# A change to a kernel

A Trainium2 kernel in raw Bass. Each change is traced through the code before it is run; then its result is given, and at the end why.

## The inputs

From the reference program:

~~~python
kernel_name = 'mk_metaformer_d1_conv_nchw256_r4_a75ec5'
_drawn_inputs = setup_inputs
def setup_inputs(seed: int=0):
    np.random.seed(seed)
    _w = jnp.asarray
    def _rec_inputs():
        import jax
        import jax.numpy as jnp
        _gk = jax.random.key(seed)
        x = 7.22e-05 + 1 * jax.random.normal(jax.random.fold_in(_gk, 1), (8, 64, 16, 16), jnp.float32)
        return x
    x = _rec_inputs()
    def _L0_conv_setup():
        import jax, jax.numpy as jnp
        import numpy as np
        key = jax.random.key(seed)
        ks = jax.random.split(key, 7)
        B, C, H, W = (8, 64, 16, 16)
        Ck, Cv, Co = (32, 32, 64)
        s = lambda fan_in: 1.0 / np.sqrt(fan_in)
        return {'x': jax.random.normal(ks[0], (B, C, H, W), dtype=jnp.float32), 'w_kq': jax.random.normal(ks[1], (Ck, C), dtype=jnp.float32) * s(C), 'b_kq': jax.random.normal(ks[2], (Ck,), dtype=jnp.float32) * s(C), 'w_v': jax.random.normal(ks[3], (Cv, C), dtype=jnp.float32) * s(C), 'b_v': jax.random.normal(ks[4], (Cv,), dtype=jnp.float32) * s(C), 'w_o': jax.random.normal(ks[5], (Co, Cv), dtype=jnp.float32) * s(Cv), 'b_o': jax.random.normal(ks[6], (Co,), dtype=jnp.float32) * s(Cv)}
    _L0_conv_all = _L0_conv_setup()
    _L0_conv_in = {k: v for k, v in _L0_conv_all.items() if k in ('w_kq', 'b_kq', 'w_v', 'b_v', 'w_o', 'b_o')}
    del _L0_conv_all
    def _L0_ffn_setup():
        import jax, jax.numpy as jnp
        import numpy as np
        N_EXPERTS = 8
        TOP_K = 2
        key = jax.random.key(seed)
        ks = jax.random.split(key, 5)
        B, T, C, E, H = (8, 512, 64, 8, 682)
        scale = 1.0 / np.sqrt(C)
        return {'x': jax.random.normal(ks[0], (B, T, C), dtype=jnp.float32), 'router_w': jax.random.normal(ks[1], (E, C), dtype=jnp.float32) * scale, 'w1': jax.random.normal(ks[2], (E, H, C), dtype=jnp.float32) * scale, 'w2': jax.random.normal(ks[3], (E, C, H), dtype=jnp.float32) * (1.0 / np.sqrt(H)), 'w3': jax.random.normal(ks[4], (E, H, C), dtype=jnp.float32) * scale}
    _L0_ffn_all = _L0_ffn_setup()
    _L0_ffn_in = {k: v for k, v in _L0_ffn_all.items() if k in ('router_w', 'w1', 'w2', 'w3')}
    del _L0_ffn_all
    return {'x': x, 'L0_conv_w_kq': _L0_conv_in['w_kq'], 'L0_conv_b_kq': _L0_conv_in['b_kq'], 'L0_conv_w_v': _L0_conv_in['w_v'], 'L0_conv_b_v': _L0_conv_in['b_v'], 'L0_conv_w_o': _L0_conv_in['w_o'], 'L0_conv_b_o': _L0_conv_in['b_o'], 'L0_ffn_router_w': _L0_ffn_in['router_w'], 'L0_ffn_w1': _L0_ffn_in['w1'], 'L0_ffn_w2': _L0_ffn_in['w2'], 'L0_ffn_w3': _L0_ffn_in['w3']}
def setup_inputs(seed=0):
    import zlib
    import numpy as np
    out = dict(_drawn_inputs(seed))
    spreads = {}
    factors = {'L0_conv_b_kq': 4.796}
    for name, (base, spread) in spreads.items():
        noise = np.random.default_rng([zlib.crc32(name.encode()), seed]).standard_normal(out[name].shape)
        drawn = base * np.exp(spread * noise) if base else spread * noise
        out[name] = jnp.asarray(drawn.astype(out[name].dtype))
    for name, factor in factors.items():
        out[name] = (out[name] * factor).astype(out[name].dtype)
    return out
~~~

## The kernel

This version passes the check below. Parts that the changes do not touch are left out, as marked.

~~~python
from contextlib import ExitStack
import concourse.bass as bass
from concourse import mybir
F32 = mybir.dt.float32
BF16 = mybir.dt.bfloat16
I32 = mybir.dt.int32
U32 = mybir.dt.uint32
ALU = mybir.AluOpType
ACT = mybir.ActivationFunctionType
AX = mybir.AxisListType
B, C, N = 8, 64, 256
CK = 32
E, H = 8, 682
K_TOP = 2
P = 128
TILES = B * N // P
BLK = 512
TPB = N // P
QUARTERS = 4
EPS = (1e-6, 1e-5)
GROUPS = ((0, 2), (2, 4), (4, 8), (8, 12), (12, 16))
GROUP_OF = (0, 1, 2, 2, 3, 3, 4, 4)
# ... lines 23 to 33 stand in the diff
OPENED = (0, 8, 16, NS)
# ... lines 35 to 53 stand in the diff
        def sb(name, shape, dt=F32):
# ... lines 55 to 61 stand in the diff
        before = sb("before", [P, P], BF16)
        ones = sb("ones", [P, P], BF16)
        carry = sb("carry", [P, B + 1, E], BF16)
        order = sb("order", [P, E])
# ... lines 66 to 68 left out
        slot_at = sb("slot_at", [P, NS])
        slot_no = sb("slot_no", [P, 1])
        zeros = sb("zeros", [P, ZW])
        y_row = sb("y_row", [P, NS], I32)
        weights = sb("weights", [P, WSLOTS, WW])
# ... lines 74 to 119 left out
        passed = sb("passed", [P, NS, E - 1])
        starts = sb("starts", [P, NS, E - 1])
        owner = sb("owner", [P, NS])
        first = sb("first", [P, NS])
        of_owner = sb("of_owner", [P, NS, E])
        starts_e = sb("starts_e", [P, NS, E])
        owned = sb("owned", [P, NS])
        row_at = sb("row_at", [P, NS])
# ... lines 128 to 140 stand in the diff
        result = sb("result", [P, B, P])
        wk, wr_in, bk = proj[:, 0:CK], proj[:, CK:CK + E], proj[0:CK, CK + E:]
        wv_x, wo_x = vo[:, 0:C + 1], vo[:, C + 1:]
        x_loaded = [sem("x_loaded_first"), sem("x_loaded_rest")]
        consts_loaded = sem("consts_loaded")
        ident_zeroed, ident_made = sem("ident_zeroed"), sem("ident_made")
        center_made, rows_set = sem("center_made"), sem("rows_set")
        products_done, products_copied = sem("products_done"), sem("products_copied")
        bias_logits_done, wu_ready = sem("bias_logits_done"), sem("wu_ready")
        ones_made, tables_made = sem("ones_made"), sem("tables_made")
        zeros_made, xs_cleared = sem("zeros_made"), sem("xs_cleared")
        dve_step = sem("dve_step")
        moments_ready, variance_ready = sem("moments_ready"), sem("variance_ready")
        rstd_ready, scale_ready = sem("rstd_ready"), sem("scale_ready")
        xn_ready = sem("xn_ready")
        xT_done, xT_ready = sem("xT_done"), sem("xT_ready")
        kq_done, kq_ready = sem("kq_done"), sem("kq_ready")
        u_done, u_ready = sem("u_done"), sem("u_ready")
        x_logits_ready = sem("x_logits_ready")
        sim_done, max_ready, probs_ready = sem("sim_done"), sem("max_ready"), sem("probs_ready")
        probsT_done, probsT_ready = sem("probsT_done"), sem("probsT_ready")
        attn_done, sum_inverted, t_ready = sem("attn_done"), sem("sum_inverted"), sem("t_ready")
        moments_t_ready, tn_ready = sem("moments_t_ready"), sem("tn_ready")
        chosen_ready, taken_ready = sem("chosen_ready"), sem("taken_ready")
        rank_done, rank_read, pos_ready = sem("rank_done"), sem("rank_read"), sem("pos_ready")
        carry_ready, counts_ready = sem("carry_ready"), sem("counts_ready")
        dispatched = [sem(f"dispatched{p}") for p in range(PHASES)]
        variance_t_ready, rstd_t_ready = sem("variance_t_ready"), sem("rstd_t_ready")
        shifted, exponents, gates_ready = sem("shifted"), sem("exponents"), sem("gates_ready")
# ... lines 170 to 176 stand in the diff
        y_copied, y_turned, y_out_ready = sem("y_copied"), sem("y_turned"), sem("y_out_ready")
        y_scattered = [sem(f"y_scattered{i}") for i in range(RING)]
        y_loaded = [sem(f"y_loaded{q}") for q in range(QUARTERS)]
        y_weighted, summed = sem("y_weighted"), sem("summed")
        result_turned, result_ready = sem("result_turned"), sem("result_ready")
# ... lines 182 to 209 stand in the diff
        def store(engine, q, h):
            engine.wait_ge(result_ready, q + 1)
            engine.dma_start(out[:, images(q), P * h:P * (h + 1)],
                             result[C * h:C * (h + 1), images(q), :]).then_inc(stored, 16)
        block = ctx.enter_context(nc.Block())
        @block.sync
        def _(sp):
            early = (slice(0, 4), slice(4, TILES))
            sp.dma_start(x_sb[:, early[0], E:], x_tok[:, early[0], :]).then_inc(x_loaded[0], 16)
            sp.dma_start(vo[0:CK, :], value_output).then_inc(consts_loaded, 16)
            sp.dma_start(vo[CK:CK + 1, C + 1:], b_o).then_inc(consts_loaded, 16)
            sp.dma_start(proj[:], projections).then_inc(consts_loaded, 16)
            sp.dma_start(x_sb[:, early[1], E:], x_tok[:, early[1], :]).then_inc(x_loaded[1], 16)
            sp.wait_ge(zeros_made, 1)
            for q in range(QUARTERS):
                part = xs[E * CAP // QUARTERS * q:E * CAP // QUARTERS * (q + 1), :]
# ... lines 226 to 264 stand in the diff
            all_scattered(sp)
            for q in range(0, QUARTERS, 2):
                load_results(sp, q)
            for q in range(QUARTERS):
                store(sp, q, 0)
            sp.wait_ge(stored, 16 * 2 * QUARTERS)
        @block.gpsimd
        def _(pool):
            def count_up(dst, pattern, start, per_partition):
# ... lines 274 to 289 left out
            def scatter_row(n):
                b, at = divmod(n, TPB * K_TOP)
                if at == 0:
                    pool.wait_ge(pos_ready, b + 1)
                    pool.wait_ge(tn_ready, b + 1)
                    if b == 0:
                        pool.wait_ge(xs_cleared, 16 * QUARTERS)
                nc.gpsimd.indirect_dma_start(
# ... lines 298 to 304 stand in the diff
                nc.gpsimd.indirect_dma_start(
                    ys, bass.IndirectOffsetOnAxis(ap=y_row[:, j:j + 1], axis=0),
                    y_out[:, i % RING, h, :], None).then_inc(y_scattered[i % RING], 16)
            nc.gpsimd.memset(ident[:], 0.0).then_inc(ident_zeroed, 1)
            nc.gpsimd.memset(zeros[:], 0.0).then_inc(zeros_made, 1)
            nc.gpsimd.memset(neg_half[:], -0.5).then_inc(ident_made, 1)
            pool.wait_ge(ident_zeroed, 1)
            nc.gpsimd.affine_select(out=ident[:], in_=ident[:], compare_op=ALU.not_equal, fill=1.0, base=0,
                                    pattern=[[-1, P]], channel_multiplier=1).then_inc(ident_made, 1)
            pool.wait_ge(ident_made, 2)
# ... lines 315 to 320 stand in the diff
            inverse_deviation(2)
            pool.wait_ge(ones_made, 2)
            nc.gpsimd.affine_select(out=before[:], in_=ones[:], compare_op=ALU.is_gt, fill=0.0, base=0,
                                    pattern=[[1, P]], channel_multiplier=-1).then_inc(tables_made, 1)
            count_up(xrows[:].bitcast(I32)[:, :, :, ID], [[K_TOP, TILES], [1, K_TOP]], 0, TILES * K_TOP)
            count_up(base[:], [[CAP, E]], 0, 0)
            count_up(steps_sub[:], [[SUB, MOST]], SUB, 0)
            inverse_deviation(3)
            for p in range(PHASES):
                count_up(slot_at[:, OPENED[p]:OPENED[p + 1]], [[SUB, OPENED[p + 1] - OPENED[p]]], 0, 0)
            count_up(slot_no[:], [[1, 1]], 0, 1)
            count_up(y_row[:], [[SUB, NS]], PARK, 1)
            nc.gpsimd.affine_select(out=upto[:], in_=upto[:], compare_op=ALU.is_ge, fill=0.0, base=0,
                                    pattern=[[1, E], [-1, E]], channel_multiplier=0).then_inc(tables_made, 1)
# ... lines 335 to 359 stand in the diff
            def normalise(b):
                act.wait_ge(scale_ready, 2 * (GROUP_OF[b] + 1))
                for t in range(TPB * b, TPB * (b + 1)):
                    ins = nc.scalar.activation(xn[:, t, :], x_sb[:, t, E:], ACT.Identity,
                                               bias=shift_x[:, t:t + 1], scale=rstd[:, t:t + 1])
                ins.then_inc(xn_ready, 1)
            def xT_copy(b):
# ... lines 367 to 369 left out
                nc.scalar.copy(xT[0:C, b % 2, :], T_BANK[0:C, 0:N]).then_inc(xT_ready, 1)
# ... lines 371 to 410 left out
            for b in range(B):
# ... lines 412 to 415 left out
                if b + 1 < B:
                    probsT_copy(b + 1)
                if b + 2 < B:
                    exponentials(b + 2)
                if b + 3 == B:
                    nc.scalar.preload_act_table(ACT.Silu)
                if b + 4 < B:
                    normalise(b + 4)
            def columns(i):
# ... lines 425 to 456 stand in the diff
            all_scattered(act)
            for q in range(1, QUARTERS, 2):
                load_results(act, q)
            for q in range(QUARTERS):
# ... lines 461 to 463 left out
                nc.scalar.copy(result[:, images(q), :], bank[q][:, 0:N].rearrange("p (b n) -> p b n", n=P)
# ... lines 465 to 468 left out
        def _(dve):
            steps = [0]
            def chain(ins):
                steps[0] += 1
                ins.then_inc(dve_step, 1)
                dve.wait_ge(dve_step, steps[0])
            def x_statistics(g):
                for t in range(*GROUPS[g]):
                    ins = nc.vector.bn_stats(parts[:, 0, t, :], x_sb[:, t, E:])
                chain(ins)
                for t in range(*GROUPS[g]):
                    ins = nc.vector.bn_aggr(moments[:, t, :], parts[:, 0, t, :])
                ins.then_inc(moments_ready, 1)
            def scales(g):
                part = slice(*GROUPS[g])
                dve.wait_ge(rstd_ready, g + 1)
                nc.vector.scalar_tensor_tensor(out=shift_x[:, part], in0=moments[:, part, 0], scalar=-1.0, in1=rstd[:, part],
                                               op0=ALU.mult, op1=ALU.mult).then_inc(scale_ready, 1)
                nc.vector.tensor_tensor(std[:, part], variance[:, part], rstd[:, part], ALU.mult).then_inc(scale_ready, 1)
            def x_logits(b):
                dve.wait_ge(u_ready, b + 1)
                dve.wait_ge(scale_ready, 2 * (GROUP_OF[b] + 1))
                nc.vector.tensor_tensor(x_sb[:, tiles(b), 0:E], u_sb[:, tiles(b), TX + 1:],
                                        std[:, tiles(b)].unsqueeze(2).to_broadcast([P, TPB, E]),
                                        ALU.mult).then_inc(x_logits_ready, 1)
# ... lines 494 to 497 left out
            def residual(b):
# ... lines 499 to 503 left out
                for i in range(TPB):
                    ins = nc.vector.scalar_tensor_tensor(out=rows[:, TPB * b + i, 0:TX], in0=o[:, i, 0:TX],
                                                         scalar=inv_sum[:, b, i:i + 1], in1=x_sb[:, TPB * b + i, :],
                                                         op0=ALU.mult, op1=ALU.add)
                ins.then_inc(t_ready, 1)
            def choose(b):
                dve.wait_ge(t_ready, b + 1)
                if b == 0:
                    dve.wait_ge(tables_made, TABLES)
                for t in range(TPB * b, TPB * (b + 1)):
                    ins = nc.vector.max(out=sorted8[:, t, :], in_=rows[:, t, 0:E])
                chain(ins)
                for t in range(TPB * b, TPB * (b + 1)):
                    ins = nc.vector.max_index(out=index8[:, t, :], in_max=sorted8[:, t, :], in_values=rows[:, t, 0:E])
# ... lines 518 to 526 left out
            def t_statistics(b):
                for t in range(TPB * b, TPB * (b + 1)):
                    ins = nc.vector.bn_stats(parts[:, 1, t, :], rows[:, t, E:TX])
                chain(ins)
                for t in range(TPB * b, TPB * (b + 1)):
                    ins = nc.vector.bn_aggr(moments_t[:, t, :], parts[:, 1, t, :])
                ins.then_inc(moments_t_ready, 1)
            def normalise_t(b):
# ... lines 535 to 537 left out
                for t in range(TPB * b, TPB * (b + 1)):
                    ins = nc.vector.tensor_scalar(xrows[:, t, :, 0:C], rows[:, t:t + 1, E:TX].to_broadcast([P, K_TOP, C]),
                                                  moments_t[:, t, 0:1], rstd_t[:, t:t + 1], ALU.subtract, ALU.mult)
                ins.then_inc(tn_ready, 1)
# ... lines 542 to 549 left out
            def positions(b):
                dve.wait_ge(rank_done, b + 1)
                rank = RANK_BANK[:, 0:TPB * E].rearrange("p (t e) -> p t e", e=E)
# ... lines 553 to 556 left out
                nc.vector.tensor_tensor(place[:, b % 2, :, :, :], chosen[:, tiles(b), :, :],
                                        rank.unsqueeze(2).to_broadcast([P, TPB, K_TOP, E]),
                                        ALU.mult).then_inc(rank_read, 1)
# ... lines 560 to 563 left out
            def subtiles_of_experts(p):
                dve.wait_ge(counts_ready, p + 1)
                last = p == PHASES - 1
                dims = [P, E, MOST]
                chain(nc.vector.scalar_tensor_tensor(out=over[:], in0=taken_by[:, p, :].unsqueeze(2).to_broadcast(dims),
                                                     scalar=float(SUB - 1) if last else 0.0,
                                                     in1=steps_sub[:].unsqueeze(1).to_broadcast(dims),
                                                     op0=ALU.add, op1=ALU.is_ge))
                chain(nc.vector.tensor_reduce(full[:], over[:], AX.X, ALU.add))
                if p > 0:
                    chain(nc.vector.tensor_tensor(full[:], full[:], used[:, p - 1, :], ALU.subtract))
                chain(nc.vector.tensor_tensor(upto_full[:], upto[:], full[:].unsqueeze(1).to_broadcast([P, E, E]),
                                              ALU.mult))
                chain(nc.vector.tensor_reduce(ends[:], upto_full[:], AX.X, ALU.add))
            def owners_of_slots(p):
                own = slice(OPENED[p], OPENED[p + 1])
# ... lines 580 to 585 left out
                nc.vector.tensor_copy(table[:, 0, own], owner[:, own]).then_inc(dve_step, 1)
# ... lines 587 to 590 left out
            def rows_of_slots(p):
                own = slice(OPENED[p], OPENED[p + 1])
                n = OPENED[p + 1] - OPENED[p]
                all_e = [P, n, E]
                if p == 0:
                    nc.vector.scalar_tensor_tensor(out=table[:, 1, own], in0=owner[:, own], scalar=float(CAP),
                                                   in1=row_at[:, own], op0=ALU.mult, op1=ALU.add).then_inc(table_ready, 1)
# ... lines 598 to 608 left out
            def used_up(p):
                chain(nc.vector.tensor_scalar(given[:], ends[:], float(OPENED[p + 1] - OPENED[p]), None, ALU.min))
                before_ = slice(0, E - 1)
                if p == 0:
                    chain(nc.vector.tensor_copy(used[:, p, :], given[:]))
                else:
                    chain(nc.vector.tensor_tensor(used[:, p, :], used[:, p - 1, :], given[:], ALU.add))
                chain(nc.vector.tensor_tensor(used[:, p, 1:], used[:, p, 1:], given[:, before_], ALU.subtract))
            def occupancy(p):
                own = slice(OPENED[p], OPENED[p + 1])
# ... lines 619 to 633 left out
            def weigh():
# ... lines 635 to 640 left out
                nc.vector.tensor_tensor(gates[:], expo[:, :, 0:K_TOP], share[:].unsqueeze(2).to_broadcast([P, TILES, K_TOP]),
                                        ALU.mult).then_inc(gates_ready, 1)
# ... lines 643 to 648 left out
            nc.vector.tensor_scalar(center[:], ident[0:C, 0:C], 1.0 / C, None, ALU.subtract).then_inc(center_made, 1)
# ... lines 650 to 653 left out
            nc.vector.tensor_copy(wuT[:], bank[0][0:C, 0:C + 1]).then_inc(products_copied, 1)
            nc.vector.tensor_copy(wr[:], bank[0][0:C, 2 * C:2 * C + E]).then_inc(products_copied, 1)
            nc.vector.tensor_copy(wu_x[0:C, TX + 1:], bank[0][0:C, 2 * C:2 * C + E]).then_inc(wu_ready, 1)
            nc.vector.tensor_copy(wu_x[:, E:TX], bank[0][0:C + 1, 3 * C:4 * C]).then_inc(wu_ready, 1)
            scales(0)
            dve.wait_ge(bias_logits_done, 1)
            nc.vector.tensor_copy(wu_x[:, 0:E], bank[1][0:C + 1, 0:E]).then_inc(wu_ready, 1)
# ... lines 661 to 668 left out
            x_logits(1)
            scales(3)
            x_statistics(4)
# ... lines 672 to 684 stand in the diff
                else:
                    dve.wait_ge(keep_ready, 1)
                    nc.vector.copy_predicated(y_row[:, own], keep[:, own], ids).then_inc(y_row_ready, 1)
            for b in range(B):
                residual(b)
                if b == B - 2:
                    pair_up(0)
# ... lines 692 to 696 left out
                if b + 3 < B:
                    x_logits(b + 3)
                positions(b)
                normalise_t(b)
                if b + 1 == KNOWN[0]:
# ... lines 702 to 723 stand in the diff
                if (i, s) == (0, 0):
# ... lines 725 to 752 stand in the diff
                dve.wait_ge(y_loaded[q], 16)
                nc.vector.tensor_tensor(weighted[:, quarter(q), :, :], y_in[:, quarter(q), :, :],
                                        gates[:, quarter(q), :].unsqueeze(3).to_broadcast([P, TILES // QUARTERS, K_TOP, C]),
                                        ALU.mult).then_inc(y_weighted, 1)
# ... lines 757 to 760 left out
        def _(pe):
            def transpose_x(b):
# ... lines 763 to 765 left out
                for i in range(TPB):
                    ins = nc.tensor.transpose(T_BANK[0:C, P * i:P * (i + 1)], xn[:, TPB * b + i, :], ident[:])
                ins.then_inc(xT_done, 1)
# ... lines 769 to 773 left out
            def value_out(b):
                if b >= 1:
                    pe.wait_ge(u_ready, b)
                for i in range(TPB):
                    ins = nc.tensor.matmul(U_BANK[:, UX * i:UX * (i + 1)], xT[:, b % 2, P * i:P * (i + 1)], wu_x[:],
                                           start=True, stop=True)
                ins.then_inc(u_done, 1)
            def similarity(b):
# ... lines 782 to 784 left out
                for i in range(2):
                    ins = nc.tensor.matmul(S_BANK[b % 2][:, N * i:N * (i + 1)], kq[:, b % 3, P * i:P * (i + 1)],
                                           kq[:, b % 3, :], start=True, stop=True)
                ins.then_inc(sim_done, 1)
            def transpose_probs(b):
# ... lines 790 to 792 left out
                for i in range(2):
                    for j in range(2):
                        ins = nc.tensor.transpose(PT_BANK[:, N * j + P * i:N * j + P * (i + 1)],
                                                  probs[:, b % 2, i, P * j:P * (j + 1)], ident[:])
                ins.then_inc(probsT_done, 1)
            def attend(b):
                pe.wait_ge(probsT_ready, b + 1)
                pe.wait_ge(u_ready, b + 1)
                if b >= 1:
                    pe.wait_ge(t_ready, b)
                for i in range(2):
                    for j in range(2):
                        ins = nc.tensor.matmul(O_BANK[:, (TX + 1) * i:(TX + 1) * (i + 1)],
                                               probsT[:, b % 2, j, P * i:P * (i + 1)], u_sb[:, 2 * b + j, 0:TX + 1],
                                               start=(j == 0), stop=(j == 1))
                ins.then_inc(attn_done, 1)
            def rank(b):
                if b == 0:
                    pe.wait_ge(tables_made, TABLES)
                else:
                    pe.wait_ge(rank_read, b)
                    pe.wait_ge(carry_ready, b)
                pe.wait_ge(taken_ready, b + 1)
                nc.tensor.matmul(RANK_BANK[:, 0:TPB * E], before[:], taken[:, tiles(b), :], start=True, stop=False)
                nc.tensor.matmul(RANK_BANK[:, E:TPB * E], ones[:], taken[:, TPB * b, :], start=False, stop=False)
                if b + 1 in KNOWN:
                    sums = RANK_BANK[:, TPB * E:(TPB + 1) * E]
                    for t in range(TPB * b, TPB * (b + 1)):
                        nc.tensor.matmul(sums, ones[:], taken[:, t, :], start=False, stop=False)
                    nc.tensor.matmul(sums, ones[:], carry[:, b, :], start=False, stop=False)
                nc.tensor.matmul(RANK_BANK[:, 0:TPB * E], ones[:], carry[:, b:b + 1, :].to_broadcast([P, TPB, E]),
                                 start=False, stop=True).then_inc(rank_done, 1)
# ... lines 825 to 829 left out
            nc.tensor.matmul(bank[0][0:C, 2 * C:2 * C + E], center[:], wr_in, start=True, stop=True).then_inc(products_done, 1)
# ... lines 831 to 833 left out
            nc.tensor.matmul(bank[1][0:C + 1, 0:E], wuT[:], wr[:], start=True, stop=True).then_inc(bias_logits_done, 1)
# ... lines 835 to 845 left out
            for b in range(B - 1):
# ... lines 847 to 854 left out
                if b + 1 < B:
                    transpose_probs(b + 1)
                rank(b)
            def turn_x(i):
                pe.wait_ge(x_paired, i + 1)
                if i == 0:
# ... lines 861 to 905 stand in the diff
                if i >= 1:
# ... lines 907 to 936 stand in the diff
                    nc.tensor.matmul(bank[b // 2][C * h:C * (h + 1), at:at + P], rows[:, TPB * b + h, E:TX], ident[:],
                                     start=(b % 2 == 0), stop=False)
            for q in range(QUARTERS):
                pe.wait_ge(summed, q + 1)
                for b in range(2 * q, 2 * (q + 1)):
                    at = P * (b % 2)
                    ins = nc.tensor.matmul(bank[q][:, at:at + P], total_y[:, tiles(b), :], ident[:],
                                           start=False, stop=(b % 2 == 1))
                ins.then_inc(result_turned, 1)
def kernel(**inputs):
    import numpy as np
# ... lines 948 to 957 stand in the diff
        "x_tok": a["x"].reshape(B, C, N // P, P).transpose(3, 0, 2, 1).reshape(P, TILES, C),
        "projections": np.concatenate([a["L0_conv_w_kq"].T, a["L0_ffn_router_w"].T,
                                       np.pad(a["L0_conv_b_kq"], (0, C - CK))[:, None]], axis=1),
        "value_output": np.concatenate([a["L0_conv_w_v"], a["L0_conv_b_v"][:, None], a["L0_conv_w_o"].T], axis=1),
        "b_o": a["L0_conv_b_o"][None],
        "experts": w,
    }
    arrays = {k: np.ascontiguousarray(v) for k, v in arrays.items()}
# ... lines 966 to 973 left out
~~~

## The check

Each version is built for the chip and then run in the instruction-level simulator with its race detector on. The run must end, and the outputs must be finite and agree with the reference within bounds. A version can fail by a data race, a semaphore race, a deadlock, NaN or inf, wrong values, a read of memory that it has not written, or a refusal by the build. The simulator fills memory that was never written with NaN and refuses most reads of bytes that still belong to an earlier tile.

## Change 1, to the kernel above

~~~diff
--- before.py
+++ after.py
@@ -23,11 +23,10 @@
 TX = E + C
 UX = TX + 1 + E
 SUB = P
-HALVES = 2
-PAIR = HALVES * SUB
+QUAD = 4
 CAP = B * N
 NS = E + (K_TOP * CAP - 1) // SUB
-NT = -(-NS // HALVES)
+NQ = -(-NS // QUAD)
 MOST = CAP // SUB
 KNOWN = (4, 6, B)
 PHASES = len(KNOWN)
@@ -35,19 +34,20 @@
 assert all(OPENED[p + 1] <= -(-(K_TOP * N * KNOWN[p] - E * (SUB - 1)) // SUB) for p in range(PHASES - 1))
 RW = C + 1
 ID = C
-CHUNKS = -(-H // P)
-HP = CHUNKS * P
+FULL = H // P
+TAIL = H - FULL * P
+TAIL_AT = FULL * P
+TAIL_W = C + TAIL
+HP = TAIL_AT + TAIL_W
+CHUNKS = FULL + 1
 WW = HP + CHUNKS * C
-STEPS = CHUNKS // 2
+STEPS = CHUNKS
 PARK = K_TOP * CAP
 YROWS = PARK + NS * SUB
-WSLOTS = 8
-XRING = 8
-RING = 8
-ROWS_AT_ONCE = TPB * K_TOP * 6 + 2
-ROWS_OF_ROUND = (2, 2, 2)
-assert ROWS_AT_ONCE + sum(ROWS_OF_ROUND) == TPB * K_TOP * B
-HRING = 2 * STEPS
+WQUADS = 3
+WSLOTS = WQUADS * QUAD
+XRING = 4
+RING = 4
 ZW = E * CAP * RW // (QUARTERS * P * 8)
 def metaformer(nc, x_tok, projections, value_output, b_o, experts, xs, ys, out):
     with ExitStack() as ctx:
@@ -55,7 +55,8 @@
             return ctx.enter_context(nc.sbuf_tensor(name, shape, dt))
         def sem(name):
             return ctx.enter_context(nc.semaphore(name))
-        bank = [ctx.enter_context(nc.psum_tensor(f"bank{i}", [P, BLK], F32)) for i in range(8)]
+        psum = ctx.enter_context(nc.psum_tensor("psum", [P, 8, BLK], F32))
+        bank = [psum[:, i, :] for i in range(8)]
         ident = sb("ident", [P, P])
         neg_half = sb("neg_half", [P, TILES])
         center = sb("center", [C, C])
@@ -128,13 +129,13 @@
         limit = sb("limit", [P, NS])
         table = sb("table", [P, 2, NS], I32)
         keep = sb("keep", [P, NS], I32)
-        x_in = sb("x_in", [P, XRING, HALVES, RW])
-        x_pairs = sb("x_pairs", [P, 2, HALVES, 2, C])
-        x_cols = sb("x_cols", [P, 2, PAIR])
+        x_in = sb("x_in", [P, XRING, QUAD, RW])
+        x_pairs = sb("x_pairs", [P, 2, QUAD, 2, C])
+        x_cols = sb("x_cols", [P, 2, QUAD * SUB])
         act_sb = sb("act_sb", [P, 3, BLK])
-        hid = sb("hid", [P, HRING, BLK])
-        y_cols = sb("y_cols", [P, 2, P])
-        y_out = sb("y_out", [P, RING, HALVES, C])
+        hid = sb("hid", [P, 2, STEPS, BLK])
+        y_cols = sb("y_cols", [P, 2, 2 * P])
+        y_out = sb("y_out", [P, RING, QUAD, C])
         y_in = sb("y_in", [P, TILES, K_TOP, C])
         weighted = sb("weighted", [P, TILES, K_TOP, C])
         total_y = sb("total_y", [P, TILES, C])
@@ -170,7 +171,7 @@
         keep_ready, table_ready = sem("keep_ready"), sem("table_ready")
         w_loaded = [sem(f"w_loaded{i}") for i in range(WSLOTS)]
         x_in_loaded = [sem(f"x_in_loaded{i}") for i in range(XRING)]
-        x_paired, y_row_ready = sem("x_paired"), sem("y_row_ready")
+        x_paired, y_row_ready, hid_cleared = sem("x_paired"), sem("y_row_ready"), sem("hid_cleared")
         x_turned, x_cols_ready = sem("x_turned"), sem("x_cols_ready")
         h1_done, h3_done = sem("h1_done"), sem("h3_done")
         silu_done, hid_done, hid_used = sem("silu_done"), sem("hid_done"), sem("hid_used")
@@ -182,28 +183,31 @@
         stored = sem("stored")
         S_BANK, PT_BANK, O_BANK = bank[0:2], bank[2], bank[3]
         T_BANK, K_BANK, U_BANK, RANK_BANK = bank[4], bank[5], bank[6], bank[7]
-        H1_BANK, H3_BANK, Y_BANK, X_BANK, R_BANK = bank[0:2], bank[2:5], bank[5], bank[6], bank[7]
+        H1_BANK, H3_BANK, Y_BANK, X_BANK, R_BANK = bank[0:2], (bank[4], bank[3], bank[2]), bank[5], bank[6], bank[7]
+        TAIL_BANKS = psum[:, 1:3, 0:2 * SUB]
         TABLES = 9 + PHASES
         CONST_DMAS = 3
-        PER_TILE = 16 * HALVES
-        def halves(i):
-            return range(min(HALVES, NS - HALVES * i))
+        def members(i):
+            return range(min(QUAD, NS - QUAD * i))
+        def landed_in(i):
+            return 16 * sum(len(members(k)) for k in range(i % XRING, i + 1, XRING))
         def live(i, columns):
-            n = len(halves(i))
-            return columns.rearrange("p (c q) -> p c q", q=PAIR)[:, :, 0:n * SUB]
+            return columns[:, 0:SUB * len(members(i))]
+        def tail_at(h):
+            return 2 * SUB * (h % 2) + SUB * (h // 2)
         def tiles(b):
             return slice(TPB * b, TPB * (b + 1))
         def phase_of(b):
             return next(p for p in range(PHASES) if b < KNOWN[p])
-        def pairs_of(p):
-            return range(-(-OPENED[p] // HALVES), -(-OPENED[p + 1] // HALVES))
+        def quads_of(p):
+            return range(-(-OPENED[p] // QUAD), -(-OPENED[p + 1] // QUAD))
         def quarter(q):
             return slice(TILES // QUARTERS * q, TILES // QUARTERS * (q + 1))
         def images(q):
             return slice(B // QUARTERS * q, B // QUARTERS * (q + 1))
         def all_scattered(engine):
             for r in range(RING):
-                engine.wait_ge(y_scattered[r], 16 * sum(len(halves(i)) for i in range(r, NT, RING)))
+                engine.wait_ge(y_scattered[r], 16 * sum(len(members(i)) for i in range(r, NQ, RING)))
         def load_results(engine, q):
             by_token = ys[0:PARK, :].rearrange("(p t k) c -> p t k c", t=TILES, k=K_TOP)
             engine.dma_start(y_in[:, quarter(q), :, :], by_token[:, quarter(q), :, :]).then_inc(y_loaded[q], 16)
@@ -226,39 +230,39 @@
                 sp.dma_start(part.rearrange("(p r) c -> p (r c)", p=P).rearrange("p (r z) -> p r z", z=ZW),
                              zeros[:].unsqueeze(1).to_broadcast([P, 8, ZW])).then_inc(xs_cleared, 16)
             def load_weights(i, owners):
-                if i >= WSLOTS // HALVES:
-                    sp.wait_ge(hid_used, STEPS * (i - WSLOTS // HALVES + 1))
-                for h in halves(i):
-                    s = (HALVES * i + h) % WSLOTS
-                    sp.dma_start(weights[:, s, :], experts[bass.ds(owners[h], 1)].rearrange("o p c -> p (o c)")
-                                 ).then_inc(w_loaded[s], 16)
+                if i >= WQUADS:
+                    sp.wait_ge(hid_used, i - WQUADS + 1)
+                for h in members(i):
+                    slot = (QUAD * i + h) % WSLOTS
+                    sp.dma_start(weights[:, slot, :], experts[bass.ds(owners[h], 1)].rearrange("o p c -> p (o c)")
+                                 ).then_inc(w_loaded[slot], 16)
             def owners_of(i):
-                return [sp.value_load(table[0:1, 0, HALVES * i + h:HALVES * i + h + 1], min_val=0, max_val=E - 1)
-                        for h in halves(i)]
+                return [sp.value_load(table[0:1, 0, QUAD * i + h:QUAD * i + h + 1], min_val=0, max_val=E - 1)
+                        for h in members(i)]
             def rows_of(i):
-                return [sp.value_load(table[0:1, 1, HALVES * i + h:HALVES * i + h + 1], min_val=0, max_val=E * CAP - SUB)
-                        for h in halves(i)]
+                return [sp.value_load(table[0:1, 1, QUAD * i + h:QUAD * i + h + 1], min_val=0, max_val=E * CAP - SUB)
+                        for h in members(i)]
             def load_rows(i, at):
                 if i >= XRING:
                     sp.wait_ge(y_row_ready, i - XRING + 1)
                     sp.wait_ge(x_paired, i - XRING + 1)
-                for h in halves(i):
+                for h in members(i):
                     sp.dma_start(x_in[:, i % XRING, h, :], xs[bass.ds(at[h], SUB), :]).then_inc(x_in_loaded[i % XRING], 16)
             def landed(p):
                 sp.wait_ge(dispatched[p], 16 * TPB * K_TOP * (KNOWN[p] - (KNOWN[p - 1] if p else 0)))
             sp.wait_ge(table_ready, 1)
             load_weights(0, owners_of(0))
-            early_rows = [rows_of(i) for i in range(2)]
+            early_rows = [rows_of(0)]
             landed(0)
-            for i in pairs_of(0):
-                load_rows(i, early_rows[i] if i < 2 else rows_of(i))
+            for i in quads_of(0):
+                load_rows(i, early_rows[i] if i < 1 else rows_of(i))
                 if i > 0:
                     load_weights(i, owners_of(i))
             for p in range(1, PHASES):
                 sp.wait_ge(table_ready, p + 1)
-                for i in pairs_of(p):
+                for i in quads_of(p):
                     at = rows_of(i)
-                    if i == pairs_of(p)[0]:
+                    if i == quads_of(p)[0]:
                         landed(p)
                     load_rows(i, at)
                     load_weights(i, owners_of(i))
@@ -298,7 +302,7 @@
                     xs, bass.IndirectOffsetOnAxis(ap=pos[:, b, at:at + 1], axis=0),
                     xrows[:, TPB * b + at // K_TOP, at % K_TOP, :], None).then_inc(dispatched[phase_of(b)], 16)
             def scatter_result(j):
-                i, h = divmod(j, HALVES)
+                i, h = divmod(j, QUAD)
                 if h == 0:
                     pool.wait_ge(y_out_ready, i + 1)
                     pool.wait_ge(y_row_ready, i + 1)
@@ -315,6 +319,7 @@
             inverse_deviation(0)
             inverse_deviation(1)
             nc.gpsimd.memset(ones[:], 1.0).then_inc(ones_made, 1)
+            nc.gpsimd.memset(hid[:, :, FULL, :], 0.0).then_inc(hid_cleared, 1)
             nc.gpsimd.memset(upto[:], 1.0).then_inc(ones_made, 1)
             count_up(order[:], [[1, E]], 0, 0)
             count_up(carry[:, 0, :], [[CAP // P, E]], 0, 0)
@@ -335,25 +340,13 @@
             inverse_deviation(4)
             pool.wait_ge(tables_made, TABLES)
             t_deviation(0)
-            rows_done, results_done = 0, 0
             for b in range(B):
-                own = range(TPB * K_TOP * b, min(TPB * K_TOP * (b + 1), ROWS_AT_ONCE))
+                own = range(TPB * K_TOP * b, TPB * K_TOP * (b + 1))
                 for n in own:
                     if n == own[-1] and b + 1 < B:
                         t_deviation(b + 1)
                     scatter_row(n)
-                    rows_done += 1
-            for i in range(NT):
-                pool.wait_ge(h1_done, STEPS * i + 1)
-                paced = i < len(ROWS_OF_ROUND)
-                for n in range(ROWS_OF_ROUND[i] if paced else 0):
-                    scatter_row(rows_done)
-                    rows_done += 1
-                for n in range(0 if paced else HALVES + i % 2):
-                    if results_done < HALVES * (i - 1):
-                        scatter_result(results_done)
-                        results_done += 1
-            for j in range(results_done, NS):
+            for j in range(NS):
                 scatter_result(j)
         @block.scalar
         def _(act):
@@ -425,32 +418,39 @@
                 act.wait_ge(x_turned, i + 1)
                 if i >= 2:
                     act.wait_ge(h3_done, STEPS * (i - 1))
-                n = SUB * len(halves(i))
-                nc.scalar.copy(x_cols[:, i % 2, 0:n], X_BANK[:, 0:n]).then_inc(x_cols_ready, 1)
+                nc.scalar.copy(live(i, x_cols[:, i % 2, :]), live(i, X_BANK)).then_inc(x_cols_ready, 1)
             def silu(g):
+                i, s = divmod(g, STEPS)
                 act.wait_ge(h1_done, g + 1)
                 if g >= 3:
                     act.wait_ge(hid_done, g - 2)
-                i = g // STEPS
-                nc.scalar.activation(live(i, act_sb[:, g % 3, :]), live(i, H1_BANK[g % 2][:]), ACT.Silu
-                                     ).then_inc(silu_done, 1)
+                if s < FULL:
+                    nc.scalar.activation(live(i, act_sb[:, g % 3, :]), live(i, H1_BANK[g % 2]), ACT.Silu
+                                         ).then_inc(silu_done, 1)
+                else:
+                    act.wait_ge(h3_done, g + 1)
+                    nc.scalar.activation(act_sb[0:TAIL, g % 3, :].rearrange("p (k n) -> p k n", k=2),
+                                         TAIL_BANKS[C:C + TAIL], ACT.Silu).then_inc(silu_done, 1)
             def y_copy(i):
-                act.wait_ge(hid_used, STEPS * (i + 1))
+                act.wait_ge(hid_used, i + 1)
                 if i >= 2:
                     act.wait_ge(y_turned, i - 1)
-                n = C * len(halves(i))
-                nc.scalar.copy(y_cols[0:n, i % 2, :], Y_BANK[0:n, 0:P]).then_inc(y_copied, 1)
+                n = len(members(i))
+                whole, odd = P * (n // 2), C * (n % 2)
+                ins = nc.scalar.copy(y_cols[:, i % 2, 0:whole], Y_BANK[:, 0:whole])
+                if odd:
+                    ins = nc.scalar.copy(y_cols[0:odd, i % 2, whole:whole + P], Y_BANK[0:odd, whole:whole + P])
+                ins.then_inc(y_copied, 1)
             columns(0)
-            for i in range(NT):
-                if i >= 2:
-                    y_copy(i - 2)
+            for i in range(NQ):
+                if i >= 1:
+                    y_copy(i - 1)
                 silu(STEPS * i)
-                silu(STEPS * i + 1)
-                if i + 1 < NT:
+                if i + 1 < NQ:
                     columns(i + 1)
-                silu(STEPS * i + 2)
-            y_copy(NT - 2)
-            y_copy(NT - 1)
+                for s in range(1, STEPS):
+                    silu(STEPS * i + s)
+            y_copy(NQ - 1)
             nc.scalar.preload_act_table(ACT.Exp)
             act.wait_ge(shifted, 1)
             nc.scalar.activation(expo[:], shift[:], ACT.Exp).then_inc(exponents, 1)
@@ -672,13 +672,13 @@
             x_logits(2)
             scales(4)
             def pair_up(i):
-                slot, n = i % XRING, len(halves(i))
-                dve.wait_ge(x_in_loaded[slot], PER_TILE * (i // XRING) + 16 * n)
+                slot, n = i % XRING, len(members(i))
+                dve.wait_ge(x_in_loaded[slot], landed_in(i))
                 if i >= 2:
                     dve.wait_ge(x_turned, i - 1)
                 nc.vector.tensor_copy(x_pairs[:, i % 2, 0:n, :, :], x_in[:, slot, 0:n, 0:C].unsqueeze(2)
                                       .to_broadcast([P, n, 2, C])).then_inc(x_paired, 1)
-                own = slice(HALVES * i, HALVES * i + n)
+                own = slice(QUAD * i, QUAD * i + n)
                 ids = x_in[:, slot, 0:n, ID].bitcast(I32)
                 if own.stop <= OPENED[PHASES - 1]:
                     nc.vector.tensor_copy(y_row[:, own], ids).then_inc(y_row_ready, 1)
@@ -702,22 +702,26 @@
                     subtiles_of_experts(0)
                     owners_of_slots(0)
                     rows_of_slots(0)
-            pair_up(1)
             used_up(0)
             subtiles_of_experts(1)
             def multiply(g):
+                i, s = divmod(g, STEPS)
                 dve.wait_ge(silu_done, g + 1)
                 dve.wait_ge(h3_done, g + 1)
-                if g >= HRING:
-                    dve.wait_ge(hid_used, g - HRING + 1)
-                i = g // STEPS
-                nc.vector.tensor_tensor(live(i, hid[:, g % HRING, :]), live(i, H3_BANK[g % 3][:]),
-                                        live(i, act_sb[:, g % 3, :]), ALU.mult).then_inc(hid_done, 1)
+                if i >= 2:
+                    dve.wait_ge(hid_used, i - 1)
+                if s < FULL:
+                    nc.vector.tensor_tensor(live(i, hid[:, i % 2, s, :]), live(i, H3_BANK[g % 3]),
+                                            live(i, act_sb[:, g % 3, :]), ALU.mult).then_inc(hid_done, 1)
+                else:
+                    nc.vector.tensor_tensor(hid[0:TAIL, i % 2, s, :].rearrange("p (k n) -> p k n", k=2), TAIL_BANKS[0:TAIL],
+                                            act_sb[0:TAIL, g % 3, :].rearrange("p (k n) -> p k n", k=2),
+                                            ALU.mult).then_inc(hid_done, 1)
             def results(i):
                 dve.wait_ge(y_turned, i + 1)
                 if i >= RING:
-                    dve.wait_ge(y_scattered[i % RING], PER_TILE * (i // RING))
-                n = len(halves(i))
+                    dve.wait_ge(y_scattered[i % RING], 16 * sum(len(members(k)) for k in range(i % RING, i, RING)))
+                n = len(members(i))
                 nc.vector.tensor_copy(y_out[:, i % RING, 0:n, :], R_BANK[:, 0:C * n].rearrange("p (h c) -> p h c", c=C)
                                       ).then_inc(y_out_ready, 1)
             def tables_between(i, s):
@@ -725,28 +729,27 @@
                     owners_of_slots(1)
                 elif (i, s) == (0, 1):
                     rows_of_slots(1)
+                elif (i, s) == (0, 4):
+                    used_up(1)
+                elif (i, s) == (0, 5):
+                    subtiles_of_experts(2)
                 elif (i, s) == (1, 1):
-                    used_up(1)
-                elif (i, s) == (1, 2):
-                    subtiles_of_experts(2)
-                elif (i, s) == (2, 1):
                     owners_of_slots(2)
-                elif (i, s) == (3, 1):
+                elif (i, s) == (1, 3):
                     rows_of_slots(2)
-                elif (i, s) == (4, 1):
+                elif (i, s) == (1, 5):
                     occupancy(2)
-                elif (i, s) == (7, 1):
+                elif (i, s) == (3, 4):
                     gate_shifts()
-            for i in range(NT):
+            for i in range(NQ):
                 for s in range(STEPS):
                     multiply(STEPS * i + s)
-                    if s == 0 and i + 2 < NT:
-                        pair_up(i + 2)
+                    if s == 0 and i >= 1:
+                        results(i - 1)
                     tables_between(i, s)
-                if i >= 2:
-                    results(i - 2)
-            results(NT - 2)
-            results(NT - 1)
+                if i + 1 < NQ:
+                    pair_up(i + 1)
+            results(NQ - 1)
             weigh()
             dve.wait_ge(gates_ready, 1)
             for q in range(QUARTERS):
@@ -861,45 +864,52 @@
                     pe.wait_ge(u_ready, B)
                 else:
                     pe.wait_ge(x_cols_ready, i)
-                for h in halves(i):
+                for h in members(i):
                     ins = nc.tensor.transpose(X_BANK[:, P * h:P * (h + 1)], x_pairs[:, i % 2, h, :, :], ident[:])
                 ins.then_inc(x_turned, 1)
             def up(g):
                 i, s = divmod(g, STEPS)
                 if s == 0:
                     pe.wait_ge(x_cols_ready, i + 1)
-                    for h in halves(i):
-                        j = HALVES * i + h
+                    for h in members(i):
+                        j = QUAD * i + h
                         pe.wait_ge(w_loaded[j % WSLOTS], 16 * (j // WSLOTS + 1))
                 if g >= 2:
                     pe.wait_ge(silu_done, g - 1)
                 if g >= 3:
                     pe.wait_ge(hid_done, g - 2)
-                for half in range(2):
-                    at = P * (2 * s + half)
-                    for h in halves(i):
-                        slot = (HALVES * i + h) % WSLOTS
-                        dst = slice(PAIR * half + SUB * h, PAIR * half + SUB * (h + 1))
-                        src = slice(SUB * h, SUB * (h + 1))
-                        first_ = nc.tensor.matmul(H1_BANK[g % 2][:, dst], weights[0:C, slot, at:at + P],
+                for h in members(i):
+                    slot = (QUAD * i + h) % WSLOTS
+                    src = slice(SUB * h, SUB * (h + 1))
+                    if s < FULL:
+                        first_ = nc.tensor.matmul(H1_BANK[g % 2][:, src], weights[0:C, slot, P * s:P * (s + 1)],
                                                   x_cols[0:C, i % 2, src], start=True, stop=True)
-                        second_ = nc.tensor.matmul(H3_BANK[g % 3][:, dst], weights[C:P, slot, at:at + P],
+                        second_ = nc.tensor.matmul(H3_BANK[g % 3][:, src], weights[C:P, slot, P * s:P * (s + 1)],
                                                    x_cols[C:P, i % 2, src], start=True, stop=True)
+                    else:
+                        rows_ = slice(C * (h % 2), C * (h % 2 + 1))
+                        ins = nc.tensor.matmul(TAIL_BANKS[0:TAIL_W, h % 2, SUB * (h // 2):SUB * (h // 2 + 1)],
+                                               weights[rows_, slot, TAIL_AT:TAIL_AT + TAIL_W], x_cols[rows_, i % 2, src],
+                                               start=True, stop=True)
+                        if h % 2 == 0:
+                            first_ = ins
+                        else:
+                            second_ = ins
                 first_.then_inc(h1_done, 1)
                 second_.then_inc(h3_done, 1)
-            def down(g):
-                i, s = divmod(g, STEPS)
-                pe.wait_ge(hid_done, g + 1)
-                if s == 0 and i >= 1:
+            def down(i):
+                if i >= 1:
                     pe.wait_ge(y_copied, i)
-                for half in range(2):
-                    chunk = 2 * s + half
-                    at = HP + C * chunk
-                    for h in halves(i):
-                        slot = (HALVES * i + h) % WSLOTS
-                        src = slice(PAIR * half + SUB * h, PAIR * half + SUB * (h + 1))
-                        ins = nc.tensor.matmul(Y_BANK[C * h:C * (h + 1), 0:P], weights[:, slot, at:at + C],
-                                               hid[:, g % HRING, src], start=(chunk == 0), stop=(chunk == CHUNKS - 1))
+                else:
+                    pe.wait_ge(hid_cleared, 1)
+                for s in range(STEPS):
+                    pe.wait_ge(hid_done, STEPS * i + s + 1)
+                    for h in members(i):
+                        slot = (QUAD * i + h) % WSLOTS
+                        at = SUB * h if s < FULL else tail_at(h)
+                        ins = nc.tensor.matmul(Y_BANK[C * (h % 2):C * (h % 2 + 1), P * (h // 2):P * (h // 2 + 1)],
+                                               weights[:, slot, HP + C * s:HP + C * (s + 1)], hid[:, i % 2, s, at:at + SUB],
+                                               start=(s == 0 and h < 2), stop=(s == STEPS - 1), skip_group_check=True)
                 ins.then_inc(hid_used, 1)
             def turn_y(i):
                 pe.wait_ge(y_copied, i + 1)
@@ -907,30 +917,27 @@
                     pe.wait_ge(y_out_ready, i)
                 else:
                     pe.wait_ge(rank_read, B)
-                n = C * len(halves(i))
-                nc.tensor.transpose(R_BANK[:, 0:n], y_cols[0:n, i % 2, :], ident[0:n, 0:n]).then_inc(y_turned, 1)
+                n = len(members(i))
+                for k in range(-(-n // 2)):
+                    m = C * min(2, n - 2 * k)
+                    ins = nc.tensor.transpose(R_BANK[:, P * k:P * k + m], y_cols[0:m, i % 2, P * k:P * (k + 1)], ident[0:m, 0:m])
+                ins.then_inc(y_turned, 1)
             turn_x(0)
             attend(B - 1)
-            for i in range(NT + 2):
-                if i < NT:
-                    up(STEPS * i)
-                    if i == 0:
-                        rank(B - 1)
-                        pe.wait_ge(t_ready, B)
-                    up(STEPS * i + 1)
-                if i + 1 < NT:
+            for i in range(NQ):
+                up(STEPS * i)
+                if i == 0:
+                    rank(B - 1)
+                    pe.wait_ge(t_ready, B)
+                if i + 1 < NQ:
                     turn_x(i + 1)
-                if 2 <= i < NT:
-                    turn_y(i - 2)
-                if i < NT:
-                    up(STEPS * i + 2)
-                if 1 <= i <= NT:
-                    for s in range(STEPS):
-                        down(STEPS * (i - 1) + s)
-                if i >= NT:
-                    turn_y(i - 2)
-            pe.wait_ge(silu_done, STEPS * NT)
-            pe.wait_ge(hid_done, STEPS * NT)
+                if i >= 1:
+                    turn_y(i - 1)
+                for s in range(1, STEPS):
+                    up(STEPS * i + s)
+                down(i)
+            turn_y(NQ - 1)
+            pe.wait_ge(hid_done, STEPS * NQ)
             for b in range(B):
                 at = P * (b % 2)
                 for h in range(TPB):
@@ -948,10 +955,14 @@
     import concourse.bacc as bacc
     from concourse.bass_utils import run_bass_kernel_spmd
     a = {k: np.asarray(v) for k, v in inputs.items()}
-    w = np.zeros((E, P, WW), a["L0_ffn_w1"].dtype)
-    w[:, 0:C, 0:H] = a["L0_ffn_w1"].transpose(0, 2, 1)
-    w[:, C:P, 0:H] = a["L0_ffn_w3"].transpose(0, 2, 1)
-    w2 = np.zeros((E, HP, C), a["L0_ffn_w2"].dtype)
+    w1, w3 = a["L0_ffn_w1"].transpose(0, 2, 1), a["L0_ffn_w3"].transpose(0, 2, 1)
+    w = np.zeros((E, P, WW), w1.dtype)
+    w[:, 0:C, 0:TAIL_AT] = w1[:, :, 0:TAIL_AT]
+    w[:, C:P, 0:TAIL_AT] = w3[:, :, 0:TAIL_AT]
+    for half in (slice(0, C), slice(C, P)):
+        w[:, half, TAIL_AT:TAIL_AT + TAIL] = w3[:, :, TAIL_AT:]
+        w[:, half, TAIL_AT + C:HP] = w1[:, :, TAIL_AT:]
+    w2 = np.zeros((E, CHUNKS * P, C), a["L0_ffn_w2"].dtype)
     w2[:, 0:H] = a["L0_ffn_w2"].transpose(0, 2, 1)
     w[:, :, HP:] = w2.reshape(E, CHUNKS, P, C).transpose(0, 2, 1, 3).reshape(E, P, CHUNKS * C)
     arrays = {
~~~

### Trace

1. Hunks in order.
- Constants: QUAD=4, NS=39, NQ=10, FULL=5, TAIL=42, TAIL_AT=640, TAIL_W=106, HP=746, CHUNKS=STEPS=6, WW=1130, WSLOTS=12, XRING=RING=4.
- PSUM: one tensor `psum`, with `bank[i]` as views of it.
- SBUF: `x_in`, `x_pairs`, `x_cols`, `hid`, `y_cols`, `y_out` reshaped.
- Semaphore `hid_cleared` added.
- Banks: H3 is now banks (4,3,2); `TAIL_BANKS` is banks 1 and 2, columns 0:256.
- Helpers: `members`, `landed_in`, `tail_at`, `quads_of`.
- SP: loads four slots per trip and waits on `hid_used` per quad.
- Pool: a memset of `hid[:, :, FULL, :]`; scatters no longer paced by `h1_done`.
- ACT: tail branch in `silu`, new `y_copy`, new loop order.
- DVE: `pair_up(1)` ahead of the loop removed; `multiply` has a tail branch; new table times; `pair_up(i + 1)` after the step loop.
- PE: tail matmuls, `down(i)` per quad, `turn_y` in two transposes, new loop order.
- Host: tail weight packing.

2. Space. `weights` goes from 8·1152·4=36864 to 12·1130·4=54240 bytes. `hid` gains 12288, `x_pairs` 2048, `x_cols` 2048, `y_cols` 1024. Growth is about 34.8 KB per partition. Some allocations are left out, so no exact total can be formed; the large visible buffers, with estimates for the hidden ones, come to roughly 190 KB, against about 208 KiB usable. No refusal is shown here.

3. Is the tail arithmetic right? Columns 640:682 hold w3 and 704:746 hold w1, in both partition halves. A K=64, M=106 matmul puts w3·x at partitions 0:42 and w1·x at 64:106. ACT reads `TAIL_BANKS[C:C + TAIL]` and writes `act_sb[0:TAIL...]`; DVE takes one PSUM input, `TAIL_BANKS[0:TAIL]`. Column `tail_at(h)` = 256·(h%2)+128·(h//2) agrees with bank h%2, column 128·(h//2). Layouts agree, and start partitions 0 and 64 are quadrant starts.

4. Do different row tiles write one bank? Even h uses rows 0:64 into bank 1, odd h rows 64:128 into bank 2. In full steps H1 (banks 0,1) uses rows 0:64 and H3 (4,3,2) rows 64:128. For s=5, g%2=1 and g%3=2, so the tail takes banks 1 and 2 every time. The two row tiles stay in separate banks.

5. Could up(7) overwrite bank 1 while multiply(5) reads it? up(7) itself waits only `hid_done` ≥ 5, while multiply(5) makes 6. However, `down(0)` precedes up(6) on PE and waits `pe.wait_ge(hid_done, STEPS * i + s + 1)` up to 6. That earlier wait orders the read before the write.

6. `down` and its start flags: `start=(s == 0 and h < 2)`. h=0 clears the bits of bank 5 on partitions 0:64, h=1 on 64:128. h=2 and h=3 then find clear bits in columns 128:256 and overwrite. This is the first idiom the Trainium skill's PSUM page gives for groups that share a bank and quadrant, on disjoint columns.

7. First banks on entry. up(0) writes banks 0 and 4, former S and T banks, after `x_cols_ready` ≥ 1; ACT's reads of them come earlier in its order. up(1) writes bank 3, the former O bank, after `pe.wait_ge(t_ready, B)`. turn_y(0) follows `y_copied`, which depends on multiply(0..5), behind `positions(B - 1)` on DVE.

8. SP side. quads_of is 0..1, 2..3, 4..9. Quad 1's rows and weights need only `table_ready` ≥ 1 and `landed(0)`. `landed_in(9)` = 16·(4+4+3)=176, which is right. SP does not hold back quad 1.

9. Now the new loop orders, first trip, by queue.
- PE: `turn_x(0)`, `attend(7)`, `up(0)`, `rank(7)`, wait `t_ready` ≥ 8, `turn_x(1)`, then up(1)..up(5), `down(0)`.
- ACT: `columns(0)`, `silu(0)`, `columns(1)`, silu(1)..silu(5).
- DVE: multiply(0), `owners_of_slots(1)`, multiply(1), `rows_of_slots(1)`, multiply(2)..multiply(5), and only then `pair_up(1)`.

10. What does `turn_x(1)` wait for? Its first line is `pe.wait_ge(x_paired, i + 1)`, so `x_paired` ≥ 2. The semaphore is raised in `pair_up`: once by `pair_up(0)` at b == B - 2. The second call, `pair_up(1)` before the loop, is deleted. The replacement is `if i + 1 < NQ: pair_up(i + 1)`, at the indentation of `for s in range(STEPS)`, so it runs after all six multiplies of trip 0.

11. Can DVE reach it? multiply(0) passes: `silu_done` 1 and `h3_done` 1 come from up(0). multiply(1) waits `dve.wait_ge(silu_done, g + 1)` = 2 and `h3_done` ≥ 2. Both need up(1), which stands behind `turn_x(1)` on PE. PE is stopped at `x_paired` ≥ 2. ACT is stopped too: `columns(1)` waits `x_turned` ≥ 2 and stands before silu(1).

12. Might a left-out line raise `x_paired`? Lines 692 to 696 are left out. In the passing code the calls were pair_up(0), pair_up(1), then pair_up(i + 2) from i=0. They cover every index once, and an extra one among those lines would have repeated a pair and its counts. Those lines are unchanged, so none supplies the second increment.

The cycle is therefore: PE `turn_x(1)` → DVE `pair_up(1)` → DVE multiply(1) → PE up(1) → PE `turn_x(1)`. In the old order `pair_up(1)` preceded the loop and `pair_up(i + 2)` followed the first multiply of a trip, so no such cycle existed.

13. Remaining places. Pool's memset of `hid` precedes the table increments DVE waits for in `choose(0)`, and `down(0)` waits `hid_cleared`; hid rows 42:128 of the tail chunk are zero. In the last quad, three members, `silu` also reads bank 2 columns 128:256, which step s=2 has written. `y_copy` for three members copies 128 columns and then partitions 0:64. `y_scattered` totals match the members. None of these fails before step 11.

14. Weighing. The cycle of step 12 holds on every schedule, since each of the three queues is in order and the increment sits behind the wait. It is met in trip 0, before any tail step runs, and no earlier race was found in the printed lines. The forecast is a hang, with PE at `x_paired` ≥ 2, ACT at `x_turned` ≥ 2 and DVE at `silu_done` ≥ 2.

Verdict before the run: it deadlocks (chance of passing: 3 in 100).

### Result

The version deadlocked.

~~~text
DeadlockException: Deadlock detected!
simulate(): machine quiescent with 8 timeline(s) still parked — deadlock:
  Core 0: ACT waits for PE, PE waits for DVE, DVE waits for ACT.
  Core 0: ACT is stuck at I-1668 (TensorCopy, kernel.py:421): x_turned (Sem174) is 1 and must be >= 2. PE I-3056 (Matmult, kernel.py:868) would add 1, but comes 4 instructions after I-3052, where PE is stuck; 8 more instructions would add to it.
  Core 0: PE is stuck at I-3052 (EventSemaphore, just before kernel.py:868): x_paired (Sem171) is 1 and must be >= 2. DVE I-2416 (TensorCopy, kernel.py:679) would add 1, but comes 25 instructions after I-2373, where DVE is stuck; 8 more instructions would add to it.
  Core 0: DVE is stuck at I-2373 (EventSemaphore, just before kernel.py:714): silu_done (Sem178) is 1 and must be >= 2. ACT I-1670 (Activation, kernel.py:428) would add 1, but comes 1 instruction after I-1668, where ACT is stuck; 58 more instructions would add to it.
  Core 0: SP is stuck at I-290 (TensorLoad, kernel.py:243): table_ready (Sem154) is 1 and must be >= 2. DVE I-2385 (TensorScalarPtr, kernel.py:607) would add 1, but comes 7 instructions after I-2373, where DVE is stuck; 1 more instruction would add to it.
  Core 0: PL is stuck at I-1387 (EventSemaphore, just before kernel.py:309): y_out_ready (Sem183) is 0 and must be >= 1. DVE I-2422 (TensorCopy, kernel.py:725) would add 1, but comes 29 instructions after I-2373, where DVE is stuck; 9 more instructions would add to it.
~~~

## Trying a fix

Steps 10 and 11 found it: PE waits for `x_paired` ≥ 2, ACT for `x_turned` ≥ 2, DVE for `silu_done` ≥ 2. A repair must put `pair_up(i + 1)` before `multiply(STEPS * i + 1)`, and before `results(i - 1)`, whose `turn_y(i - 1)` follows `turn_x(i + 1)`.

~~~diff
--- before.py
+++ after.py
@@ -745,9 +745,9 @@
                 for s in range(STEPS):
                     multiply(STEPS * i + s)
+                    if s == 0 and i + 1 < NQ:
+                        pair_up(i + 1)
                     if s == 0 and i >= 1:
                         results(i - 1)
                     tables_between(i, s)
-                if i + 1 < NQ:
-                    pair_up(i + 1)
             results(NQ - 1)
             weigh()
~~~

After multiply(6i), DVE supplies `x_paired` = i + 2, so `turn_x(i + 1)` and then `turn_y(i - 1)` can run. Quad 1 needs only the first table and quad 2 meets its table at (0, 1). Quad 4 is paired in trip 3, after `rows_of_slots(2)` and `occupancy(2)`. Space is unchanged. The remaining risk is a race or wrong value in the tail banks or left-out lines, which the hang kept from running; the printed waits appear to cover it. Chance of passing: 85 in 100.

The patched version passed the check.

The pass confirms that `pair_up(i + 1)` after the first multiply, ahead of `results(i - 1)`, breaks the cycle (not run on a chip). The patch cures the fault and keeps the change's quads and tail banks. It gives up pairing after the step loop: DVE now waits for the next quad's rows before `multiply(STEPS * i + 1)`. The "must" of the paragraph before the patch holds only while PE and ACT keep their printed order: moving `turn_x(i + 1)` and `columns(i + 1)` behind their step loops would also take `up(STEPS * i + 1)` out of the cycle, but this was not tested.

## Why change 1 failed

Each engine's queue is in order, so a wait deadlocks when the increment it needs stands, directly or through other queues, behind that wait. The rule comes from the printed waits and call orders. Before the change, each pairing was issued before the loop or in the trip before its `turn_x`. The Trainium skill's page on debugging hangs names unsatisfiable semaphore waits as a cause, so a chip would hang too (not run).

The trace in hindsight. The forecast before the first run was right. Steps 9 to 12 decided it: the queue orders, the deleted call and the closed cycle. Step 14 gave the stops of PE, ACT and DVE that the message repeats.

Step 2's "roughly 190 KB" rests on estimates for left-out allocations; the version was built and simulated, so space was no obstacle. Step 7's claim that ACT's reads of the old S and T banks come earlier rests partly on left-out lines. Step 12 inferred that the left-out lines hold no extra `pair_up`; the message's count for `x_paired` settles that.

The patched version keeps the tail banks, the `down` flags and the last-quad handling of steps 3 to 6 and 13, and it passes the simulator.

To carry over. When a software-pipelined loop is regrouped and a producer call moves behind a step loop, write out the first trip of every queue. Check that each prefetch wait, here `turn_x(i + 1)` on `x_paired`, is met by an increment that stands, in its own queue, ahead of every instruction that depends on what follows the wait.
